# A change to a kernel

A Trainium2 kernel in raw Bass. Each change is traced through the code before it is run; then its result is given, and at the end why.

## The inputs

From the reference program:

~~~python
kernel_name = 'mk_rec_standalone_d1_rec_r8_666160'
_drawn_inputs = setup_inputs
def setup_inputs(seed: int=0):
    np.random.seed(seed)
    _w = jnp.asarray
    def _rec_inputs():
        import jax
        import jax.numpy as jnp
        _rk = jax.random.key(seed)
        r_x_ids = jax.random.randint(jax.random.fold_in(_rk, 1), (12500,), 0, 12500, jnp.int32)
        return r_x_ids
    r_x_ids = _rec_inputs()
    def _L0_rec_setup():
        import jax, jax.numpy as jnp
        import numpy as np
        N = 12500
        E = 400000
        D = 128
        NEG_SLOPE = 0.2
        def _spmm(row, col, vals, x):
            msg = vals[:, None] * x[col]
            return jax.ops.segment_sum(msg, row, num_segments=N)
        def _layer(x_prev, row, col, vals, W_a, b_a, W_b, b_b):
            h = _spmm(row, col, vals, x_prev)
            z = (h + x_prev) @ W_a.T + b_a + h * x_prev @ W_b.T + b_b
            return jnp.where(z >= 0, z, NEG_SLOPE * z)
        key = jax.random.key(seed)
        ks = jax.random.split(key, 16)
        x_ids = jnp.arange(N, dtype=jnp.int64) if jax.config.jax_enable_x64 else jnp.arange(N, dtype=jnp.int32)
        row = jax.random.randint(ks[0], (E,), 0, N)
        col = jax.random.randint(ks[1], (E,), 0, N)
        vals = jax.random.uniform(ks[2], (E,), dtype=jnp.float32)
        def xavier(k, shape):
            fan_in, fan_out = (shape[1], shape[0])
            limit = float(np.sqrt(6.0 / (fan_in + fan_out)))
            return jax.random.uniform(k, shape, jnp.float32, -limit, limit)
        emb = xavier(ks[3], (N, D))
        inp = {'x_ids': x_ids, 'row': row, 'col': col, 'vals': vals, 'emb': emb}
        names = ['W1_1', 'W1_2', 'W2_1', 'W2_2', 'W3_1', 'W3_2']
        for i, nm in enumerate(names):
            inp[nm] = xavier(ks[4 + i], (D, D))
            inp['b' + nm[1:]] = jnp.zeros((D,), jnp.float32)
        return inp
    _L0_rec_all = _L0_rec_setup()
    _L0_rec_in = {k: v for k, v in _L0_rec_all.items() if k in ('row', 'col', 'vals', 'emb', 'W1_1', 'b1_1', 'W1_2', 'b1_2', 'W2_1', 'b2_1', 'W2_2', 'b2_2', 'W3_1', 'b3_1', 'W3_2', 'b3_2')}
    del _L0_rec_all
    return {'r_x_ids': r_x_ids, 'L0_rec_row': _L0_rec_in['row'], 'L0_rec_col': _L0_rec_in['col'], 'L0_rec_vals': _L0_rec_in['vals'], 'L0_rec_emb': _L0_rec_in['emb'], 'L0_rec_W1_1': _L0_rec_in['W1_1'], 'L0_rec_b1_1': _L0_rec_in['b1_1'], 'L0_rec_W1_2': _L0_rec_in['W1_2'], 'L0_rec_b1_2': _L0_rec_in['b1_2'], 'L0_rec_W2_1': _L0_rec_in['W2_1'], 'L0_rec_b2_1': _L0_rec_in['b2_1'], 'L0_rec_W2_2': _L0_rec_in['W2_2'], 'L0_rec_b2_2': _L0_rec_in['b2_2'], 'L0_rec_W3_1': _L0_rec_in['W3_1'], 'L0_rec_b3_1': _L0_rec_in['b3_1'], 'L0_rec_W3_2': _L0_rec_in['W3_2'], 'L0_rec_b3_2': _L0_rec_in['b3_2']}
def setup_inputs(seed=0):
    import zlib
    import numpy as np
    out = dict(_drawn_inputs(seed))
    spreads = {'L0_rec_b1_1': (0.0, 0.1),
     'L0_rec_b1_2': (0.0, 0.1),
     'L0_rec_b2_1': (0.0, 0.1),
     'L0_rec_b2_2': (0.0, 0.1),
     'L0_rec_b3_1': (0.0, 2.0),
     'L0_rec_b3_2': (0.0, 2.0)}
    factors = {'L0_rec_W1_2': 64.0}
    for name, (base, spread) in spreads.items():
        noise = np.random.default_rng([zlib.crc32(name.encode()), seed]).standard_normal(out[name].shape)
        drawn = base * np.exp(spread * noise) if base else spread * noise
        out[name] = jnp.asarray(drawn.astype(out[name].dtype))
    for name, factor in factors.items():
        out[name] = (out[name] * factor).astype(out[name].dtype)
    return out
~~~

## The kernel

This version passes the check below. Parts that the changes do not touch are left out, as marked.

~~~python
from contextlib import ExitStack
import concourse.bass as bass
from concourse import mybir
F32 = mybir.dt.float32
BF16 = mybir.dt.bfloat16
I32 = mybir.dt.int32
ALU = mybir.AluOpType
ACT = mybir.ActivationFunctionType
AX = mybir.AxisListType
P = 128
N = 12500
E = 400000
D = 128
LAYERS = 3
SLOPE = 0.2
DMA = 16
BLK = 250
NB = N // BLK
HALF = BLK // 2
COLS = E // P
GRP = 5
RING = 4
STEP = GRP * RING
TILES = -(-(COLS + NB) // STEP) * STEP
# ... lines 25 to 36 stand in the diff
XOUT = XGROUPS // XR
ROUND = 12582912.0
def graph_layers(nc, ids, row, col, vals, emb, weights, biases, out):
    ctx = ExitStack()
    with ctx:
        def sb(name, shape, dt=F32):
# ... lines 43 to 105 stand in the diff
        LANE_BANKS = [(0, BANKL), (1, BANKL), (2, LANES - 2 * BANKL)]
        const_ready = sem("const_ready")
        edges_in = sem("edges_in")
        ids_in = sem("ids_in")
        w_in = sem("w_in")
        zero_filled = sem("zero_filled")
# ... lines 112 to 133 stand in the diff
        recs_in = sem("recs_in")
        x0_idx = sem("x0_idx")
        x0_got = [sem(f"x0_got{q}") for q in range(XR)]
        x0_turned = sem("x0_turned")
        x0_kept = sem("x0_kept")
        x0_stored = [sem(f"x0_stored{q}") for q in range(XR)]
# ... lines 140 to 146 left out
        prod_ready = sem("prod_ready")
        blk_zeroed = sem("blk_zeroed")
        zconst_ready = sem("zconst_ready")
        z_ready = sem("z_ready")
        low_ready = sem("low_ready")
        new_ready = sem("new_ready")
# ... lines 153 to 162 stand in the diff
            g = nc.gpsimd
# ... lines 164 to 177 stand in the diff
                   allow_small_or_imprecise_dtypes=True).then_inc(const_ready, 1)
            g.iota(iota_t[:, :], pattern=[[1, TAB // P]], base=0, channel_multiplier=TAB // P,
                   allow_small_or_imprecise_dtypes=True).then_inc(const_ready, 1)
            pool.sem_inc(hist_done, HISTCREDIT)
            pool.sem_inc(x0_kept, 1)
            pool.sem_inc(part_ready, READYCREDIT)
            pool.sem_inc(part_added, ADDCREDIT)
            def taken_up():
                pool.sem_inc(pool_groups, 1)
            with pool.Fori(0, XOUT) as j:
                for q in range(XR):
                    pool.wait_ge(x0_idx, j * XR + (q + 1))
                    taken_up()
                    for k in range(q * XG, q * XG + XG):
                        pool.indirect_dma_start(
                            out=xg[0:HALF, k, :], out_offset=None, in_=emb,
# ... lines 194 to 210 stand in the diff
                with pool.Fori(0, STEPS) as i:
                    for gr in range(RING):
                        pool.wait_ge(idx_ready, la * GROUPS + i * RING + (gr + 1))
                        taken_up()
                        for k in range(gr * GRP, gr * GRP + GRP):
                            pool.indirect_dma_start(
                                out=xg[:, k, :], out_offset=None, in_=x_now,
                                in_offset=bass.IndirectOffsetOnAxis(ap=idx[:, k:k + 1], axis=0),
                            ).then_inc(gathered[gr], DMA)
                pool.wait_ge(part_added, ADDCREDIT + la * TILES + TILES)
# ... lines 221 to 233 left out
        def _(sp):
# ... lines 235 to 238 left out
            for k, w in enumerate(weights):
                sp.dma_start(w_raw[:, k, :], w).then_inc(w_in, DMA)
            for k, b in enumerate(biases):
                sp.dma_start(bias[0:1, 1 + k % 2, k // 2, :], b.rearrange("(a d) -> a d", a=1)).then_inc(w_in, DMA)
            sp.wait_ge(zeros_ready, 1)
            fill = sorted_edges.rearrange("(p t) c -> p (t c)", p=P)
            for k in range(4):
                sp.dma_start(fill[:, k * ZW:(k + 1) * ZW], zeros[:, 0:ZW]).then_inc(zero_filled, DMA)
            x0_out = out.rearrange("(n k r) f -> n r k f", k=XG, r=HALF)
            x0_now = x_now.rearrange("(n k r) f -> n r k f", k=XG, r=HALF)
            with sp.Fori(0, XOUT) as j:
                for q in range(XR):
                    sp.wait_ge(x0_got[q], j * (XG * DMA) + XG * DMA)
                    sp.dma_start(x0_out[bass.ds(j * XR + q, 1), :, :, 0:D].rearrange("a r k f -> (a r) k f"),
# ... lines 253 to 265 stand in the diff
            with sp.Fori(0, LAYERS) as la:
                with sp.Fori(0, NB // 2) as j:
                    for q in range(2):
                        sp.wait_ge(new_ready, la * NB + j * 2 + (q + 1))
                        sp.dma_start(
                            new_out[bass.ds(j * 2 + q, 1), bass.ds(la + 1, 1), :, :, :].rearrange("a b r h d -> (a b r) h d"),
                            x_new[q]).then_inc(stored[q], DMA)
                        sp.dma_start(new_now[bass.ds(j * 2 + q, 1), :, :, :].rearrange("a r h d -> (a r) h d"),
                                     x_new[q]).then_inc(stored[q], DMA)
            for q in range(2):
                sp.wait_ge(stored[q], LAYERS * (NB // 2) * 2 * DMA)
        @block.scalar
        def _(act):
# ... lines 279 to 281 left out
            def x0_index(col0, q):
                s.activation(idx[0:HALF, q * XG:q * XG + XG], ids_t[:, col0], ACT.Copy).then_inc(x0_idx, 1)
            def x0_keep(n, count):
                act.wait_ge(x0_turned, count)
                s.activation(xT[:, bass.ds(n * (XG * HALF), XG * HALF)], ps[:, 3, 0:XG * HALF], ACT.Copy).then_inc(x0_kept, 1)
            for n in range(XR - 1):
                x0_index(slice(n * XG, n * XG + XG), n)
            x0_keep(0, 1)
            x0_index(slice((XR - 1) * XG, XR * XG), XR - 1)
            with act.Fori(0, XOUT - 1) as j:
                for q in range(XR):
                    x0_keep(j * XR + (q + 1), j * XR + (q + 2))
                    act.wait_ge(x0_stored[q], j * (2 * DMA) + 2 * DMA)
# ... lines 295 to 319 stand in the diff
                    for q in range(2):
                        act.wait_ge(z_ready, n + (q + 1))
                        if not first:
                            act.wait_ge(new_ready, n + (q - 1))
                        s.activation(low[q], zps[q], ACT.Copy, scale=SLOPE).then_inc(low_ready, 1)
                    if first:
                        act.wait_ge(zconst_ready, la + 1)
                    for q in range(2):
                        blk = bass.ds(j * (2 * BLK) + q * BLK, BLK)
                        s.activation(hT[:, blk], zero_blk, ACT.Copy).then_inc(blk_zeroed, 1)
# ... lines 330 to 337 left out
        def _(pe):
            t = nc.tensor
            pe.wait_ge(const_ready, CONSTS)
            pe.wait_ge(w_in, 4 * LAYERS * DMA)
            for k in range(2 * LAYERS):
                last = t.transpose(ps[:, 5 + k // 4, (k % 4) * D:(k % 4 + 1) * D], w_raw[:, k, :], ident[:, :])
            last.then_inc(w_turned, 1)
            pe.wait_ge(ids_float, 1)
            t.transpose(ps[0:HALF, 7, 0:N // HALF], ids_f[:, :], ident[0:N // HALF, 0:N // HALF]).then_inc(ids_turned, 1)
# ... lines 347 to 357 stand in the diff
            with pe.Fori(0, XOUT) as j:
                for q in range(XR):
                    for r in range(SR):
                        hist(j * (XR * SR) + (q * SR + r), r)
                    pe.wait_ge(x0_got[q], j * (XG * DMA) + XG * DMA)
                    pe.wait_ge(x0_kept, j * XR + (q + 1))
# ... lines 364 to 384 stand in the diff
                    for gr in range(RING):
                        n = la * GROUPS + i * RING
                        pe.wait_ge(gathered[gr], la * (STEPS * GRP * DMA) + i * (GRP * DMA) + GRP * DMA)
                        pe.wait_ge(sel_ready, n + (gr + 1))
                        pe.wait_ge(part_added, la * TILES + i * STEP + (gr + 1) * GRP)
                        for k in range(GRP):
                            last = t.matmul(part[(gr % 2) * GRP + k], xg[:, gr * GRP + k, :],
                                            sel[:, (gr % 2) * GRP + k, :], start=True, stop=True)
                        last.then_inc(part_ready, 1)
                def dense_pair(j, first):
                    n = la * NB + j * 2
                    for q in range(2):
# ... lines 397 to 400 left out
                        for h in range(2):
                            rows = slice(h * HALF, (h + 1) * HALF)
                            t.matmul(zps[q][:, h, :], sumT[q][:, rows], w_sb[:, bass.ds(la, 1), 0, :].rearrange("p a d -> p (a d)"), start=True, stop=False)
                            t.matmul(zps[q][:, h, :], prodT[q][:, rows], w_sb[:, bass.ds(la, 1), 1, :].rearrange("p a d -> p (a d)"), start=False, stop=False)
                            last = t.matmul(zps[q][:, h, :], ones_f[0:1, 0:HALF], bias[0:1, 0, bass.ds(la, 1), :].rearrange("p a d -> p (a d)"),
                                            start=False, stop=True)
                        last.then_inc(z_ready, 1)
                    for q in range(2):
# ... lines 409 to 411 left out
                        for h in range(2):
                            last = t.transpose(tps[q][:, h * HALF:(h + 1) * HALF], x_new[q][:, h, :], ident[0:HALF, 0:HALF])
# ... lines 414 to 418 left out
        def _(dve):
            v = nc.vector
            links = [0]
            def link(ins):
                links[0] += 1
                ins.then_inc(dve_link, 1)
                dve.wait_ge(dve_link, links[0])
            v.memset(zeros, 0.0).then_inc(zeros_ready, 1)
            dve.wait_ge(ids_in, DMA)
            v.tensor_copy(ids_f[:, :], ids_c[:, :]).then_inc(ids_float, 1)
# ... lines 429 to 437 stand in the diff
                                       block_of[:, bass.ds(it * LANES, LANES)][:, :, None].to_broadcast([P, LANES, NB]),
                                       iota_b[:, None, :].to_broadcast([P, LANES, NB]), ALU.is_equal)
            with dve.Fori(0, SOUT) as j:
                for r in range(SR):
                    dve.wait_ge(hist_done, j * SR + (r + 1))
                    one_hot(j * SR + r, r).then_inc(onehot_ready, 1)
            dve.wait_ge(w_turned, 1)
            wf = w_sb[:, :, :, :].rearrange("p l k d -> p (l k d)")
# ... lines 446 to 510 stand in the diff
                        _, offs = nc.values_load_multi_w_load_instructions(
                            table[0:1, bass.ds(t0 + gr * GRP, GRP)], engines=[mybir.EngineType.DVE],
                            min_val=0, max_val=N - BLK, skip_runtime_bounds_check_because="the table holds offsets of blocks")
                        dve.wait_ge(part_ready, la * GROUPS + i * RING + (READYCREDIT + gr + 1))
                        for k in range(GRP):
                            dve.wait_ge(part_added, la * TILES + i * STEP + (ADDCREDIT + gr * GRP + k))
                            blk = hT[:, bass.ds(offs[k], BLK)]
                            v.tensor_tensor(blk, blk, part[(gr % 2) * GRP + k], ALU.add).then_inc(part_added, 1)
                            if not (last_step and gr >= RING - 2):
                                built = select(t0, gr + 2, k)
# ... lines 521 to 564 left out
~~~

## The check

Each version is built for the chip and then run in the instruction-level simulator with its race detector on. The run must end, and the outputs must be finite and agree with the reference within bounds. A version can fail by a data race, a semaphore race, a deadlock, NaN or inf, wrong values, a read of memory that it has not written, or a refusal by the build. The simulator fills memory that was never written with NaN and refuses most reads of bytes that still belong to an earlier tile. The race detector takes semaphore waits and drains, with what follows from them, as order. Queue order serves between TensorE's matmuls and transposes, except in the row-tile case below; on another engine it does not order a compute instruction's write after an earlier compute instruction's read, whatever the distance. It also counts as data races, when nothing orders them, two engines on one PSUM bank and 32-partition quadrant, reads included; two matmuls from different row tiles of one tiling mode into one bank and quadrant; and two Pool instructions in which different Q7 cores both read or both write the same 16 partitions, the cores being counted from each operand's start partition. A wait on an engine's compute instruction covers its earlier compute instructions. Most reads of SBUF or PSUM bytes last written under another tensor's name are refused, padding included.

## Change 1, to the kernel above

~~~diff
--- before.py
+++ after.py
@@ -25,12 +25,22 @@
 STEPS = TILES // STEP
 GROUPS = TILES // GRP
 LANES = 25
-RANKS = COLS // LANES
+CHUNKS = COLS // LANES
 BANKL = 10
 SR = 5
-SOUT = RANKS // SR
+SOUT = CHUNKS // SR
+PAIRS = CHUNKS // 2
 OHW = LANES * NB
-TAB = -(-TILES // P) * P
+TABW = -(-TILES // P)
+TAB = TABW * P
+RUN = 8
+RUNS = 4
+SLOTS = RUN * RUNS
+assert LANES * P + NB * 2 * (RUN - 1) <= P * SLOTS
+DUMP = TAB * P // RUN
+PACK = 256.0
+QHI = 16.0
+OPW = LANES * P
 XG = 4
 XGROUPS = N // (HALF * XG)
 XR = RING * GRP // XG
@@ -43,63 +53,78 @@
             return ctx.enter_context(nc.sbuf_tensor(name, shape, dt))
         def sem(name):
             return ctx.enter_context(nc.semaphore(name))
-        sorted_edges = nc.dram_tensor("sorted_edges", [P * TILES, 3], F32, kind="Internal").ap()
+        sorted_edges = nc.dram_tensor("sorted_edges", [DUMP + RUNS * P, RUN * 2], F32, kind="Internal").ap()
+        chunk_places = nc.dram_tensor("chunk_places", [2, CHUNKS * NB], BF16, kind="Internal").ap()
         x_now = nc.dram_tensor("x_now", [N, D], F32, kind="Internal").ap()
         tile_offsets = nc.dram_tensor("tile_offsets", [P, TAB // P], I32, kind="Internal").ap()
         hT = sb("hT", [P, N])
         xT = sb("xT", [P, N])
-        recs = sb("recs", [P, TILES, 3])
+        recs = sb("recs", [P, 3, TAB])
         xg = sb("xg", [P, RING * GRP, D])
         sel = sb("sel", [P, 2 * GRP, BLK])
         oh_tab = sb("oh_tab", [P, TAB])
         ranked = sb("ranked", [P, OHW])
         idx = sb("idx", [P, RING * GRP], I32)
-        addr = sb("addr", [P, SR, LANES], I32)
+        run_idx = sb("run_idx", [P, 2, RUNS], I32)
+        run_tab = sb("run_tab", [P, RUNS, CHUNKS])
         place = sb("place", [P, 4, LANES])
-        stage = sb("stage", [P, SR, LANES, 3])
+        stage = sb("stage", [P, 2, SLOTS, 2])
+        first10 = sb("first10", [P, 2, NB], BF16)
         w_sb = sb("w_sb", [P, LAYERS, 2, D])
         bias = sb("bias", [1, 3, LAYERS, D])
         iota_w = sb("iota_w", [P, BLK])
         iota_b = sb("iota_b", [P, NB])
+        iota_p = sb("iota_p", [P, P])
+        iota_run = sb("iota_run", [P, RUNS * P])
         iota_t = sb("iota_t", [P, TAB // P])
         ident = sb("ident", [P, P])
-        ones_f = sb("ones_f", [1, P])
+        ones_f = sb("ones_f", [P, P])
+        before_f = sb("before_f", [P, P])
         ones_b = sb("ones_b", [P, P], BF16)
-        zero_b = sb("zero_b", [P, P], BF16)
+        to_row = sb("to_row", [P, 2 * CHUNKS - 1], BF16)
         before = sb("before", [P, P], BF16)
-        after = sb("after", [P, P], BF16)
         ids_c = sb("ids_c", [N // HALF, HALF], I32)
         ids_f = sb("ids_f", [N // HALF, HALF])
         ids_t = sb("ids_t", [HALF, N // HALF])
-        tot_b = sb("tot_b", [P, NB])
-        n_tiles = sb("n_tiles", [P, NB])
-        end_tile = sb("end_tile", [P, NB])
+        small = sb("small", [P, 14, NB + 1])
         tab_f = sb("tab_f", [P, TAB // P])
         tab_i = sb("tab_i", [P, TAB // P], I32)
+        places_hl = sb("places_hl", [CHUNKS, 2, NB], BF16)
         ps = ctx.enter_context(nc.psum_tensor("ps", [P, 8, 512], F32))
-        flat = recs[:, :, :].rearrange("p t c -> p (t c)")
+        flat = recs[:, :, :].rearrange("p c t -> p (c t)")
         raw_row = flat[:, 0:COLS].bitcast(I32)
         raw_col = flat[:, COLS:2 * COLS].bitcast(I32)
         raw_val = flat[:, 2 * COLS:3 * COLS]
-        rloc = flat[:, 0:COLS]
-        block_of = hT[:, 0:COLS]
-        w_raw = hT[:, 4000:4000 + 6 * D].rearrange("p (w d) -> p w d", d=D)
-        tot = hT[:, 5000:5000 + OHW].rearrange("p (b l) -> p b l", l=LANES)
-        scan_a = hT[:, 6500:6500 + OHW].rearrange("p (b l) -> p b l", l=LANES)
-        scan_b = hT[:, 8000:8000 + OHW].rearrange("p (b l) -> p b l", l=LANES)
-        base = hT[:, 9500:9500 + OHW].rearrange("p (b l) -> p b l", l=LANES)
-        base_l = hT[0:1, 11000:11000 + OHW]
+        packed = flat[:, 0:COLS]
+        hb = hT[:, :].bitcast(BF16)
+        block_of = hb[:, 0:COLS]
+        OP0 = (COLS + 1) // 2
+        to_part = [hT[:, OP0 + q * OPW:OP0 + (q + 1) * OPW].rearrange("p (l m) -> p l m", m=P) for q in range(2)]
+        QB0 = OP0 + 2 * OPW
+        places = hb[0:2, 2 * QB0:2 * QB0 + CHUNKS * NB]
+        W0 = QB0 + (CHUNKS * NB + 1) // 2
+        assert W0 + 6 * D <= N
+        w_raw = hT[:, W0:W0 + 6 * D].rearrange("p (w d) -> p w d", d=D)
+        counts = to_part[0].rearrange("p l m -> p (l m)")[0:CHUNKS, 0:OHW].rearrange("p (b l) -> p b l", l=LANES)
+        run_to = hT[0:CHUNKS, OP0 + OPW:OP0 + OPW + RUNS * P]
+        run_add = hT[0:CHUNKS, OP0 + OPW + RUNS * P:OP0 + OPW + 2 * RUNS * P]
+        unsorted = hT[:, 0:TABW * P * 2].rearrange("p (g l f) -> p g l f", l=P, f=2)
         zeros = sel[:, :, :].rearrange("p s w -> p (s w)")
-        ZW = TILES * 3 // 4
+        ZW = (DUMP + RUNS * P) * RUN * 2 // P // 4
         assert ZW <= 2 * GRP * BLK
-        oh = oh_tab[:, :].bitcast(BF16)[:, 0:SR * OHW].rearrange("p (r l b) -> p r l b", r=SR, b=NB)
+        ohb = oh_tab[:, :].bitcast(BF16)
+        oh = ohb[:, 0:SR * OHW].rearrange("p (r l b) -> p r l b", r=SR, b=NB)
+        SLOTW = LANES * SLOTS
+        in_slot = oh_tab[:, OHW:OHW + SLOTW].rearrange("p (l c) -> p l c", c=SLOTS)
+        moved = [m[:, 0:2 * SLOTW].rearrange("p (l f c) -> p l f c", f=2, c=SLOTS)
+                 for m in (zeros, xg[:, :, :].rearrange("p s d -> p (s d)"))]
         table = oh_tab[0:1, :].bitcast(I32)
         sumT = [sel[:, 0, :], sel[:, 1, :]]
         prodT = [sel[:, 2, :], sel[:, 3, :]]
         zero_blk = sel[:, 4, :]
         low = [xg[0:HALF, 0:2, :], xg[0:HALF, 2:4, :]]
         x_new = [xg[0:HALF, 4:6, :], xg[0:HALF, 6:8, :]]
-        acc = ps[:, 0:3, :]
+        acc = ps[0:CHUNKS, 0:3, :]
         part = [ps[:, 3 * g + k // 2, BLK * (k % 2):BLK * (k % 2 + 1)] for g in range(2) for k in range(GRP)]
         zps = [ps[0:HALF, q, 0:2 * D].rearrange("p (h d) -> p h d", h=2) for q in range(2)]
         tps = [ps[:, 2 + q, 0:BLK] for q in range(2)]
@@ -112,22 +137,35 @@
         zeros_ready = sem("zeros_ready")
         dve_link = sem("dve_link")
         rank_link = sem("rank_link")
-        counted = sem("counted")
+        sum_link = sem("sum_link")
+        slot_link = sem("slot_link")
         ids_float = sem("ids_float")
         ids_turned = sem("ids_turned")
         ids_ready = sem("ids_ready")
         w_turned = sem("w_turned")
         w_ready = sem("w_ready")
-        rloc_ready = sem("rloc_ready")
+        packed_ready = sem("packed_ready")
         onehot_ready = sem("onehot_ready")
         hist_done = sem("hist_done")
-        base_ready = sem("base_ready")
+        counts_ready = sem("counts_ready")
+        sums_ready = sem("sums_ready")
+        places_ready = sem("places_ready")
+        places_stored = sem("places_stored")
+        places_in = sem("places_in")
+        run_link = sem("run_link")
+        run_to_ready = sem("run_to_ready")
+        run_turned = sem("run_turned")
+        run_tab_ready = sem("run_tab_ready")
         onehot2_ready = sem("onehot2_ready")
         rank_ready = sem("rank_ready")
         rank_read = sem("rank_read")
-        addr_ready = sem("addr_ready")
+        moved_ready = sem("moved_ready")
+        ordered = sem("ordered")
         stage_ready = sem("stage_ready")
-        scattered = [sem(f"scattered{r}") for r in range(SR)]
+        scattered = [sem(f"scattered{q}") for q in range(2)]
+        turned = sem("turned")
+        turned_kept = [sem(f"turned_kept{f}") for f in range(2)]
+        col_ready = sem("col_ready")
         tab_ready = sem("tab_ready")
         tab_stored = sem("tab_stored")
         tab_in = sem("tab_in")
@@ -153,10 +191,18 @@
         new_turned = sem("new_turned")
         xT_ready = sem("xT_ready")
         stored = [sem(f"stored{q}") for q in range(2)]
-        CONSTS = 10
+        CONSTS = 13
         HISTCREDIT = SR
         READYCREDIT = RING
         ADDCREDIT = 2 * GRP
+        TURNS = [(f, g0, min(g0 + 4, TABW)) for g0 in range(0, TABW, 4) for f in range(2)]
+        def keep_turned(eng, copy, field, *how):
+            rows = recs[:, 2 * field, :].rearrange("p (t g) -> p g t", g=TABW)
+            for m, (f, g0, g1) in enumerate(TURNS):
+                if f == field:
+                    eng.wait_ge(turned, m + 1)
+                    copy(rows[:, g0:g1, :], ps[:, m % 8, 0:(g1 - g0) * P].rearrange("p (g t) -> p g t", t=P),
+                         *how).then_inc(turned_kept[f], 1)
         block = ctx.enter_context(nc.Block())
         @block.gpsimd
         def _(pool):
@@ -164,14 +210,19 @@
             g.memset(ident[:, :], 0.0).then_inc(const_ready, 1)
             g.memset(ones_f[:, :], 1.0).then_inc(const_ready, 1)
             g.memset(ones_b[:, :], 1.0).then_inc(const_ready, 1)
-            g.memset(zero_b[:, :], 0.0).then_inc(const_ready, 1)
+            g.memset(to_row[:, :], 0.0).then_inc(const_ready, 1)
             pool.wait_ge(const_ready, 4)
+            g.memset(to_row[:, CHUNKS - 1:CHUNKS], 1.0).then_inc(const_ready, 1)
+            g.affine_select(out=before_f[:, :], in_=ones_f[:, :], compare_op=ALU.is_gt, fill=0.0,
+                            base=0, pattern=[[1, P]], channel_multiplier=-1).then_inc(const_ready, 1)
             g.affine_select(out=ident[:, :], in_=ident[:, :], compare_op=ALU.not_equal, fill=1.0,
                             base=0, pattern=[[-1, P]], channel_multiplier=1).then_inc(const_ready, 1)
             g.affine_select(out=before[:, :], in_=ones_b[:, :], compare_op=ALU.is_gt, fill=0.0,
                             base=0, pattern=[[1, P]], channel_multiplier=-1).then_inc(const_ready, 1)
-            g.affine_select(out=after[:, :], in_=ones_b[:, :], compare_op=ALU.is_ge, fill=0.0,
-                            base=0, pattern=[[-1, P]], channel_multiplier=1).then_inc(const_ready, 1)
+            g.iota(iota_p[:, :], pattern=[[1, P]], base=0, channel_multiplier=0,
+                   allow_small_or_imprecise_dtypes=True).then_inc(const_ready, 1)
+            g.iota(iota_run[:, :], pattern=[[1, RUNS * P]], base=0, channel_multiplier=0,
+                   allow_small_or_imprecise_dtypes=True).then_inc(const_ready, 1)
             g.iota(iota_b[:, :], pattern=[[1, NB]], base=0, channel_multiplier=0,
                    allow_small_or_imprecise_dtypes=True).then_inc(const_ready, 1)
             g.iota(iota_w[:, :], pattern=[[1, BLK]], base=0, channel_multiplier=0,
@@ -194,17 +245,24 @@
                             in_offset=bass.IndirectOffsetOnAxis(ap=idx[0:HALF, k:k + 1], axis=0),
                         ).then_inc(x0_got[q], DMA)
             pool.wait_ge(zero_filled, 4 * DMA)
-            with pool.Fori(0, SOUT) as j:
-                for r in range(SR):
-                    pool.wait_ge(addr_ready, j * SR + (r + 1))
-                    pool.wait_ge(stage_ready, j * SR + (r + 1))
-                    taken_up()
-                    for k in range(LANES):
-                        pool.indirect_dma_start(
-                            out=sorted_edges,
-                            out_offset=bass.IndirectOffsetOnAxis(ap=addr[:, r, k:k + 1], axis=0),
-                            in_=stage[:, r, k, :], in_offset=None,
-                        ).then_inc(scattered[r], DMA)
+            def scatter(i, q, first):
+                pool.wait_ge(stage_ready, i * 2 + (q + 1))
+                if not (first and q == 0):
+                    pool.wait_ge(scattered[1 - q], i * (RUNS * DMA) + q * (RUNS * DMA))
+                taken_up()
+                for k in range(RUNS):
+                    pool.indirect_dma_start(
+                        out=sorted_edges,
+                        out_offset=bass.IndirectOffsetOnAxis(ap=run_idx[:, q, k:k + 1], axis=0),
+                        in_=stage[:, q, k * RUN:(k + 1) * RUN, :].rearrange("p c f -> p (c f)"), in_offset=None,
+                        compute_op=ALU.add,
+                    ).then_inc(scattered[q], DMA)
+            for q in range(2):
+                scatter(0, q, True)
+            with pool.Fori(1, PAIRS) as i:
+                for q in range(2):
+                    scatter(i, q, False)
+            scatter(PAIRS, 0, False)
             for q in range(XR):
                 pool.wait_ge(x0_stored[q], XOUT * 2 * DMA)
             with pool.Fori(0, LAYERS) as la:
@@ -253,13 +311,18 @@
                                  xg[0:HALF, q * XG:q * XG + XG, :]).then_inc(x0_stored[q], DMA)
                     sp.dma_start(x0_now[bass.ds(j * XR + q, 1), :, :, :].rearrange("a r k f -> (a r) k f"),
                                  xg[0:HALF, q * XG:q * XG + XG, :]).then_inc(x0_stored[q], DMA)
+            sp.wait_ge(places_ready, 1)
+            for k in range(2):
+                sp.dma_start(chunk_places[k, :].rearrange("(c b) -> c b", b=NB), places_hl[:, k, :]).then_inc(places_stored, DMA)
+            sp.wait_ge(places_stored, 2 * DMA)
+            sp.dma_start(places, chunk_places).then_inc(places_in, DMA)
             sp.wait_ge(tab_ready, 1)
             sp.dma_start(tile_offsets, tab_i[:, :]).then_inc(tab_stored, DMA)
             sp.wait_ge(tab_stored, DMA)
-            for r in range(SR):
-                sp.wait_ge(scattered[r], SOUT * LANES * DMA)
-            sp.dma_start(recs[:, :, :], sorted_edges.rearrange("(p t) c -> p t c", p=P)).then_inc(recs_in, DMA)
-            sp.wait_ge(counted, RANKS)
+            sp.wait_ge(scattered[0], (PAIRS + 1) * RUNS * DMA)
+            sp.wait_ge(scattered[1], PAIRS * RUNS * DMA)
+            sp.dma_start(unsorted.rearrange("p g l f -> p (g l f)"),
+                         sorted_edges[0:DUMP, :].rearrange("(p t) c -> p (t c)", p=P)).then_inc(recs_in, DMA)
             sp.dma_start(table, tile_offsets.rearrange("p t -> (p t)").rearrange("(a t) -> a t", a=1)).then_inc(tab_in, DMA)
             new_out = out.rearrange("(n h r) (l d) -> n l r h d", h=2, r=HALF, d=D)
             new_now = x_now.rearrange("(n h r) d -> n r h d", h=2, r=HALF)
@@ -295,25 +358,27 @@
                     x0_index(bass.ds(j * (XR * XG) + (XR + q) * XG, XG), q)
             for n in range(XGROUPS - XR + 1, XGROUPS):
                 x0_keep(n, n + 1)
-            act.wait_ge(edges_in, 3 * DMA)
-            act.wait_ge(rloc_ready, 1)
-            def stage_records(it, r):
-                c = bass.ds(it * LANES, LANES)
-                s.activation(stage[:, r, :, 0], raw_col[:, c], ACT.Copy)
-                s.activation(stage[:, r, :, 1], rloc[:, c], ACT.Copy)
-                s.activation(stage[:, r, :, 2], raw_val[:, c], ACT.Copy).then_inc(stage_ready, 1)
-            for r in range(SR):
-                stage_records(r, r)
-            with act.Fori(1, SOUT) as j:
-                for r in range(SR):
-                    act.wait_ge(scattered[r], j * (LANES * DMA))
-                    stage_records(j * SR + r, r)
-            act.wait_ge(recs_in, DMA)
+            act.wait_ge(run_tab_ready, 1)
+            def stage_chunk(i, q, first):
+                if not first:
+                    act.wait_ge(scattered[q], i * (RUNS * DMA))
+                s.activation(run_idx[:, q, :], run_tab[:, :, bass.ds(i * 2 + q, 1)].rearrange("p k a -> p (k a)"), ACT.Copy)
+                act.wait_ge(ordered, i * 2 + (q + 1))
+                s.activation(stage[:, q, :, :], ps[:, 6 + q, 0:2 * SLOTS].rearrange("p (f c) -> p c f", f=2),
+                             ACT.Copy).then_inc(stage_ready, 1)
+            for q in range(2):
+                stage_chunk(0, q, True)
+            with act.Fori(1, PAIRS) as i:
+                for q in range(2):
+                    stage_chunk(i, q, False)
+            stage_chunk(PAIRS, 0, False)
+            keep_turned(act, s.activation, 1, ACT.Copy)
+            act.wait_ge(col_ready, 1)
             with act.Fori(0, LAYERS) as la:
                 with act.Fori(0, STEPS) as i:
                     for gr in range(RING):
                         act.wait_ge(part_ready, la * GROUPS + i * RING + (gr + 1))
-                        s.activation(idx[:, gr * GRP:gr * GRP + GRP], recs[:, bass.ds(i * STEP + gr * GRP, GRP), 0],
+                        s.activation(idx[:, gr * GRP:gr * GRP + GRP], recs[:, 0, bass.ds(i * STEP + gr * GRP, GRP)],
                                      ACT.Copy).then_inc(idx_ready, 1)
                 def dense_pair(j, first):
                     n = la * NB + j * 2
@@ -347,11 +412,11 @@
             pe.wait_ge(zeros_ready, 1)
             zb = zeros.bitcast(BF16)
             for a, lanes in LANE_BANKS:
-                t.matmul(acc[:, a, 0:lanes * NB], zero_b[:, :], zb[:, 0:lanes * NB], start=True, stop=True)
+                t.matmul(acc[:, a, 0:lanes * NB], to_row[:, 0:CHUNKS], zb[:, 0:lanes * NB], start=True, stop=True)
             def hist(it, r):
                 pe.wait_ge(onehot_ready, it + 1)
                 for a, lanes in LANE_BANKS:
-                    last = t.matmul(acc[:, a, 0:lanes * NB], ones_b[:, :],
+                    last = t.matmul(acc[:, a, 0:lanes * NB], to_row[:, bass.ds(it * -1 + (CHUNKS - 1), CHUNKS)],
                                     oh[:, r, a * BANKL:a * BANKL + lanes, :].rearrange("p l b -> p (l b)"),
                                     start=False, stop=True, skip_group_check=True)
                 last.then_inc(hist_done, 1)
@@ -364,21 +429,61 @@
                     for k in range(XG):
                         last = t.transpose(ps[:, 3, k * HALF:(k + 1) * HALF], xg[0:HALF, q * XG + k, :], ident[0:HALF, 0:HALF])
                     last.then_inc(x0_turned, 1)
-            pe.wait_ge(base_ready, 1)
-            for a, lanes in LANE_BANKS:
-                t.matmul(acc[:, a, 0:lanes * NB], ones_f[0:1, :],
-                         base_l[:, a * BANKL * NB:(a * BANKL + lanes) * NB], start=True, stop=True)
-            with pe.Fori(0, SOUT) as j:
-                for r in range(SR):
-                    pe.wait_ge(onehot2_ready, j * SR + (r + 1))
-                    for stage_, lhs in enumerate((before, after)):
-                        if stage_:
-                            pe.wait_ge(rank_read, j * SR + (r + 1))
-                        for a, lanes in LANE_BANKS:
-                            last = t.matmul(acc[:, a, 0:lanes * NB], lhs[:, :],
-                                            oh[:, r, a * BANKL:a * BANKL + lanes, :].rearrange("p l b -> p (l b)"),
-                                            start=False, stop=True, skip_group_check=True)
-                        last.then_inc(counted if stage_ else rank_ready, 1)
+            pe.wait_ge(counts_ready, 1)
+            t.matmul(ps[:, 4, 0:NB], ones_f[0:CHUNKS, :], small[0:CHUNKS, 0, 0:NB], start=True, stop=True)
+            t.matmul(ps[0:CHUNKS, 5, 0:NB], before_f[0:CHUNKS, 0:CHUNKS], small[0:CHUNKS, 0, 0:NB],
+                     start=True, stop=True).then_inc(sums_ready, 1)
+            pe.wait_ge(run_to_ready, 1)
+            for k in range(RUNS):
+                last = t.transpose(ps[:, 7, k * CHUNKS:(k + 1) * CHUNKS],
+                                   run_to.rearrange("c (p k) -> c k p", k=RUNS)[:, k, :], ident[0:CHUNKS, 0:CHUNKS])
+            last.then_inc(run_turned, 1)
+            pe.wait_ge(places_in, DMA)
+            def rank(i, q, first):
+                n = i * 2 + q
+                pe.wait_ge(onehot2_ready, n + 1)
+                if not first:
+                    pe.wait_ge(rank_read, n - 1)
+                mm = lambda a, l0, l1, lhs, rhs, **kw: t.matmul(
+                    ps[:, 3 * q + a, (l0 - a * BANKL) * NB:(l1 - a * BANKL) * NB], lhs, rhs, skip_group_check=True, **kw)
+                spread = lambda src, k: src[:, None, :].to_broadcast([src.shape[0], k, NB])
+                for a, lanes in LANE_BANKS:
+                    l0, l1 = a * BANKL, a * BANKL + lanes
+                    mm(a, l0, l1, ones_b[0:2, :], spread(places[:, bass.ds(n * NB, NB)], lanes), start=True, stop=False)
+                    mm(a, l0, l1, before[:, :], oh[:, q, l0:l1, :].rearrange("p l b -> p (l b)"), start=False, stop=False)
+                    if a:
+                        mm(a, l0, l1, ones_b[:, :], spread(first10[:, q, :], lanes), start=False, stop=False)
+                    for src in range(BANKL if a else 0, l1 - 1):
+                        to = max(l0, src + 1)
+                        last = mm(a, to, l1, ones_b[:, :], spread(oh[:, q, src, :], l1 - to), start=False, stop=src == l1 - 2)
+                last.then_inc(rank_ready, 1)
+            def order(i, q, first):
+                n = i * 2 + q
+                pe.wait_ge(moved_ready, n + 1)
+                if not first:
+                    pe.wait_ge(stage_ready, n - 1)
+                for k in range(LANES):
+                    last = t.matmul(ps[:, 6 + q, 0:2 * SLOTS], to_part[q][:, k, :],
+                                    moved[q][:, k, :, :].rearrange("p f c -> p (f c)"), start=k == 0, stop=k == LANES - 1)
+                last.then_inc(ordered, 1)
+            rank(0, 0, True)
+            rank(0, 1, True)
+            order(0, 0, True)
+            rank(1, 0, False)
+            order(0, 1, True)
+            with pe.Fori(1, PAIRS) as i:
+                rank(i, 1, False)
+                order(i, 0, False)
+                rank(i + 1, 0, False)
+                order(i, 1, False)
+            order(PAIRS, 0, False)
+            pe.wait_ge(recs_in, DMA)
+            for m, (f, g0, g1) in enumerate(TURNS):
+                if m >= 8:
+                    pe.wait_ge(turned_kept[f], (m - 8) // 2 + 1)
+                for k in range(g0, g1):
+                    last = t.transpose(ps[:, m % 8, (k - g0) * P:(k - g0 + 1) * P], unsorted[:, k, :, f], ident[:, :])
+                last.then_inc(turned, 1)
             pe.wait_ge(w_ready, 1)
             with pe.Fori(0, LAYERS) as la:
                 with pe.Fori(0, STEPS) as i:
@@ -429,9 +534,11 @@
             dve.wait_ge(ids_turned, 1)
             v.tensor_copy(ids_t[:, :], ps[0:HALF, 7, 0:N // HALF]).then_inc(ids_ready, 1)
             dve.wait_ge(edges_in, 3 * DMA)
-            link(v.tensor_scalar(block_of, raw_row, -(BLK - 1) / 2, 1.0 / BLK, ALU.add, ALU.mult))
-            link(v.tensor_scalar(block_of, block_of, ROUND, -ROUND, ALU.add, ALU.add))
-            v.scalar_tensor_tensor(rloc, block_of, -float(BLK), raw_row, ALU.mult, ALU.add).then_inc(rloc_ready, 1)
+            exact = hT[:, OP0:OP0 + COLS]
+            link(v.tensor_scalar(exact, raw_row, -(BLK - 1) / 2, 1.0 / BLK, ALU.add, ALU.mult))
+            link(v.tensor_scalar(block_of, exact, ROUND, -ROUND, ALU.add, ALU.add))
+            link(v.scalar_tensor_tensor(packed, block_of, -float(BLK), raw_row, ALU.mult, ALU.add))
+            v.scalar_tensor_tensor(packed, raw_col, PACK, packed, ALU.mult, ALU.add).then_inc(packed_ready, 1)
             dve.wait_ge(const_ready, CONSTS)
             def one_hot(it, r):
                 return v.tensor_tensor(oh[:, r, :, :],
@@ -446,65 +553,120 @@
             v.tensor_copy(wf[:, 0:4 * D], ps[:, 5, 0:4 * D])
             v.tensor_copy(wf[:, 4 * D:6 * D], ps[:, 6, 0:2 * D])
             v.tensor_tensor(bias[0:1, 0, :, :], bias[0:1, 1, :, :], bias[0:1, 2, :, :], ALU.add).then_inc(w_ready, 1)
-            dve.wait_ge(hist_done, RANKS + SR)
-            v.tensor_copy(tot[:, :, 0:2 * BANKL].rearrange("p b (a l) -> p a l b", a=2),
+            names = "count sum_ before_ n_tiles end_tile ones cursor run0 phase n_runs end_run start_run at shift".split()
+            of = {name: small[0:CHUNKS, k, 0:NB] for k, name in enumerate(names)}
+            whole = {name: small[:, k, 0:NB] for k, name in enumerate(names)}
+            dve.wait_ge(hist_done, CHUNKS + SR)
+            v.tensor_copy(counts[:, :, 0:2 * BANKL].rearrange("p b (a l) -> p a l b", a=2),
                           acc[:, 0:2, 0:BANKL * NB].rearrange("p a (l b) -> p a l b", b=NB))
-            link(v.tensor_copy(tot[:, :, 2 * BANKL:LANES].rearrange("p b l -> p l b"),
+            link(v.tensor_copy(counts[:, :, 2 * BANKL:LANES].rearrange("p b l -> p l b"),
                                acc[:, 2, 0:(LANES - 2 * BANKL) * NB].rearrange("p (l b) -> p l b", b=NB)))
-            link(v.tensor_reduce(tot_b[:, :], tot, AX.X, ALU.add))
-            link(v.tensor_scalar(n_tiles[:, :], tot_b[:, :], (P - 1) / 2, 1.0 / P, ALU.add, ALU.mult))
-            link(v.tensor_scalar(n_tiles[:, :], n_tiles[:, :], ROUND, -ROUND, ALU.add, ALU.add))
-            link(v.memset(tot_b[:, :], 1.0))
-            link(v.tensor_tensor_scan(end_tile[:, :], tot_b[:, :], n_tiles[:, :], 0.0, ALU.mult, ALU.add))
-            link(v.memset(scan_a, 1.0))
-            v.memset(scan_a[:, :, 0:1], 0.0)
-            v.tensor_copy(scan_b[:, :, 1:LANES], tot[:, :, 0:LANES - 1])
-            link(v.tensor_tensor(tot_b[:, :], end_tile[:, :], n_tiles[:, :], ALU.subtract))
-            link(v.tensor_scalar(scan_b[:, :, 0], tot_b[:, :], float(P), None, ALU.mult))
-            link(v.tensor_tensor_scan(base.rearrange("p b l -> p (b l)"), scan_a.rearrange("p b l -> p (b l)"),
-                                      scan_b.rearrange("p b l -> p (b l)"), 0.0, ALU.mult, ALU.add))
-            v.tensor_copy(base_l.rearrange("p (l b) -> p b l", b=NB), base[0:1, :, :]).then_inc(base_ready, 1)
+            v.memset(whole["ones"], 1.0)
+            v.tensor_reduce(of["count"], counts, AX.X, ALU.add).then_inc(counts_ready, 1)
+            dve.wait_ge(sums_ready, 1)
+            link(v.tensor_scalar(whole["sum_"], ps[:, 4, 0:NB], (P - 1) / 2, 1.0 / P, ALU.add, ALU.mult))
+            link(v.tensor_scalar(whole["n_tiles"], whole["sum_"], ROUND, -ROUND, ALU.add, ALU.add))
+            link(v.tensor_tensor_scan(whole["end_tile"], whole["ones"], whole["n_tiles"], 0.0, ALU.mult, ALU.add))
+            link(v.tensor_tensor(whole["at"], whole["end_tile"], whole["n_tiles"], ALU.subtract))
+            link(v.scalar_tensor_tensor(of["cursor"], of["at"], float(P), ps[0:CHUNKS, 5, 0:NB], ALU.mult, ALU.add))
+            link(v.tensor_scalar(of["before_"], of["cursor"], -(RUN - 1) / 2, 1.0 / RUN, ALU.add, ALU.mult))
+            link(v.tensor_scalar(of["run0"], of["before_"], ROUND, -ROUND, ALU.add, ALU.add))
+            link(v.scalar_tensor_tensor(of["phase"], of["run0"], -float(RUN), of["cursor"], ALU.mult, ALU.add))
+            link(v.tensor_tensor(of["at"], of["phase"], of["count"], ALU.add))
+            link(v.tensor_scalar(of["before_"], of["at"], (RUN - 1) / 2, 1.0 / RUN, ALU.add, ALU.mult))
+            link(v.tensor_scalar(of["n_runs"], of["before_"], ROUND, -ROUND, ALU.add, ALU.add))
+            link(v.tensor_tensor_scan(of["end_run"], of["ones"], of["n_runs"], 0.0, ALU.mult, ALU.add))
+            link(v.tensor_tensor(of["start_run"], of["end_run"], of["n_runs"], ALU.subtract))
+            link(v.scalar_tensor_tensor(of["at"], of["start_run"], float(RUN), of["phase"], ALU.mult, ALU.add))
+            link(v.tensor_scalar(of["before_"], of["at"], -(QHI - 1) / 2, 1.0 / QHI, ALU.add, ALU.mult))
+            link(v.tensor_scalar(of["cursor"], of["before_"], ROUND, -ROUND, ALU.add, ALU.add))
+            v.tensor_scalar(places_hl[:, 0, :], of["cursor"], QHI, None, ALU.mult)
+            v.scalar_tensor_tensor(places_hl[:, 1, :], of["cursor"], -QHI, of["at"],
+                                   ALU.mult, ALU.add).then_inc(places_ready, 1)
+            link(v.tensor_tensor(of["shift"], of["run0"], of["start_run"], ALU.subtract))
+            step_at = small[0:CHUNKS, names.index("start_run"), :]
+            step_by = small[0:CHUNKS, names.index("sum_"), :]
+            v.tensor_copy(step_at[:, NB:NB + 1], of["end_run"][:, NB - 1:NB])
+            v.tensor_copy(step_by[:, 0:1], of["shift"][:, 0:1])
+            v.tensor_tensor(step_by[:, 1:NB], of["shift"][:, 1:NB], of["shift"][:, 0:NB - 1], ALU.subtract)
+            v.tensor_scalar(step_by[:, NB:NB + 1], of["shift"][:, NB - 1:NB], -1.0, float(DUMP), ALU.mult, ALU.add)
+            link(v.tensor_copy(run_to, iota_run[0:CHUNKS, :]))
+            with dve.Fori(0, NB + 1) as b:
+                v.tensor_scalar(run_add, iota_run[0:CHUNKS, :], step_at[:, bass.ds(b, 1)], step_by[:, bass.ds(b, 1)],
+                                ALU.is_ge, ALU.mult).then_inc(run_link, 1)
+                dve.wait_ge(run_link, b * 2 + 1)
+                v.tensor_tensor(run_to, run_to, run_add, ALU.add).then_inc(run_link, 1)
+                dve.wait_ge(run_link, b * 2 + 2)
+            v.engine_nop().then_inc(run_to_ready, 1)
             big = ranked[:, :].rearrange("p (t b) -> p t b", b=NB)
-            link(v.tensor_tensor(big, iota_t[:, :, None].to_broadcast([P, TAB // P, NB]),
-                                 end_tile[:, None, :].to_broadcast([P, TAB // P, NB]), ALU.is_ge))
+            link(v.tensor_tensor(big, iota_t[:, :, None].to_broadcast([P, TABW, NB]),
+                                 whole["end_tile"][:, None, :].to_broadcast([P, TABW, NB]), ALU.is_ge))
             link(v.tensor_reduce(tab_f[:, :], big, AX.X, ALU.add))
             v.tensor_scalar(tab_i[:, :], tab_f[:, :], float(NB - 1), float(BLK), ALU.min, ALU.mult).then_inc(tab_ready, 1)
-            step_links = [0]
-            def rank_step(it, r, j, first):
+            dve.wait_ge(run_turned, 1)
+            v.tensor_copy(run_tab[:, :, :].rearrange("p k c -> p (k c)"), ps[:, 7, 0:RUNS * CHUNKS]).then_inc(run_tab_ready, 1)
+            def one_hot_sum(n, q):
+                one_hot(n, q).then_inc(sum_link, 1)
+                dve.wait_ge(sum_link, n + 1)
+                v.tensor_reduce(first10[:, q, :], oh[:, q, 0:BANKL, :].rearrange("p l b -> p b l"),
+                                AX.X, ALU.add).then_inc(onehot2_ready, 1)
+            def chunk(i, q, first, more):
+                n = i * 2 + q
+                links_of = [0]
                 def chain(ins):
-                    step_links[0] += 1
+                    links_of[0] += 1
                     ins.then_inc(rank_link, 1)
-                    dve.wait_ge(rank_link, it * 4 + step_links[0])
-                step_links[0] = 0
-                dve.wait_ge(rank_ready, it + 1)
-                v.tensor_tensor(ranked[:, 0:2 * BANKL * NB].rearrange("p (a x) -> p a x", a=2), acc[:, 0:2, 0:BANKL * NB],
-                                oh[:, r, 0:2 * BANKL, :].rearrange("p (a l) b -> p a (l b)", a=2), ALU.mult)
-                v.tensor_tensor(ranked[:, 2 * BANKL * NB:OHW], acc[:, 2, 0:(LANES - 2 * BANKL) * NB],
-                                oh[:, r, 2 * BANKL:LANES, :].rearrange("p l b -> p (l b)"), ALU.mult).then_inc(rank_read, 1)
-                dve.wait_ge(rank_read, it + 1)
+                    dve.wait_ge(rank_link, n * 4 + links_of[0])
+                if more:
+                    one_hot_sum(n + 1, 1 - q)
+                dve.wait_ge(rank_ready, n + 1)
+                v.tensor_tensor(ranked[:, 0:2 * BANKL * NB].rearrange("p (a x) -> p a x", a=2),
+                                ps[:, 3 * q:3 * q + 2, 0:BANKL * NB],
+                                oh[:, q, 0:2 * BANKL, :].rearrange("p (a l) b -> p a (l b)", a=2), ALU.mult)
+                v.tensor_tensor(ranked[:, 2 * BANKL * NB:OHW], ps[:, 3 * q + 2, 0:(LANES - 2 * BANKL) * NB],
+                                oh[:, q, 2 * BANKL:LANES, :].rearrange("p l b -> p (l b)"), ALU.mult).then_inc(rank_read, 1)
+                dve.wait_ge(rank_read, n + 1)
                 chain(v.tensor_reduce(place[:, 0, :], ranked[:, :].rearrange("p (l b) -> p l b", b=NB), AX.X, ALU.add))
-                chain(v.tensor_scalar(place[:, 1, :], place[:, 0, :], -(P - 1) / 2, 1.0 / P, ALU.add, ALU.mult))
+                chain(v.tensor_scalar(place[:, 1, :], place[:, 0, :], -(SLOTS - 1) / 2, 1.0 / SLOTS, ALU.add, ALU.mult))
                 chain(v.tensor_scalar(place[:, 2, :], place[:, 1, :], ROUND, -ROUND, ALU.add, ALU.add))
-                chain(v.scalar_tensor_tensor(place[:, 3, :], place[:, 2, :], -float(P), place[:, 0, :], ALU.mult, ALU.add))
+                v.scalar_tensor_tensor(place[:, 3, :], place[:, 2, :], -float(SLOTS), place[:, 0, :],
+                                       ALU.mult, ALU.add).then_inc(slot_link, 1)
                 if not first:
-                    dve.wait_ge(scattered[r], j * (LANES * DMA))
-                v.scalar_tensor_tensor(addr[:, r, :], place[:, 3, :], float(TILES), place[:, 2, :],
-                                       ALU.mult, ALU.add).then_inc(addr_ready, 1)
-            def rank_round(j, first):
-                for r in range(SR):
-                    one_hot(j * SR + r, r).then_inc(onehot2_ready, 1)
-                    rank_step(j * SR + r, r, j, first)
-            rank_round(0, True)
-            with dve.Fori(1, SOUT) as j:
-                rank_round(j, False)
+                    dve.wait_ge(ordered, n - 1)
+                v.tensor_tensor(to_part[q], place[:, 2, :][:, :, None].to_broadcast([P, LANES, P]),
+                                iota_p[:, None, :].to_broadcast([P, LANES, P]), ALU.is_equal)
+                dve.wait_ge(slot_link, n + 1)
+                chain(v.tensor_tensor(in_slot, place[:, 3, :][:, :, None].to_broadcast([P, LANES, SLOTS]),
+                                      iota_p[:, None, 0:SLOTS].to_broadcast([P, LANES, SLOTS]), ALU.is_equal))
+                for f, field in enumerate((packed, raw_val)):
+                    last = v.tensor_tensor(moved[q][:, :, f, :], in_slot,
+                                           field[:, bass.ds(n * LANES, LANES)][:, :, None].to_broadcast([P, LANES, SLOTS]),
+                                           ALU.mult)
+                last.then_inc(moved_ready, 1)
+            one_hot_sum(0, 0)
+            for q in range(2):
+                chunk(0, q, True, True)
+            with dve.Fori(1, PAIRS) as i:
+                for q in range(2):
+                    chunk(i, q, False, True)
+            chunk(PAIRS, 0, False, False)
+            keep_turned(dve, v.tensor_copy, 0)
+            dve.wait_ge(turned_kept[0], len(TURNS) // 2)
+            link(v.tensor_scalar(recs[:, 1, :], recs[:, 0, :], -(PACK - 1) / 2, 1.0 / PACK, ALU.add, ALU.mult))
+            link(v.tensor_scalar(recs[:, 1, :], recs[:, 1, :], ROUND, -ROUND, ALU.add, ALU.add))
+            row_in = hT[:, 0:TAB]
+            link(v.scalar_tensor_tensor(row_in, recs[:, 1, :], -PACK, recs[:, 0, :], ALU.mult, ALU.add))
+            v.tensor_copy(recs[:, 0, :], recs[:, 1, :]).then_inc(col_ready, 1)
+            dve.wait_ge(col_ready, 1)
+            link(v.tensor_copy(recs[:, 1, :], row_in))
+            dve.wait_ge(turned_kept[1], len(TURNS) // 2)
             link(v.memset(hT[:, :], 0.0))
-            dve.wait_ge(recs_in, DMA)
             dve.wait_ge(tab_in, DMA)
             with dve.Fori(0, LAYERS) as la:
                 def select(t0, gr, k):
                     slot = (gr % 2) * GRP + k
                     at = bass.ds(t0 + (gr * GRP + k), 1)
-                    return v.tensor_scalar(sel[:, slot, :], iota_w[:, :], recs[:, at, 1], recs[:, at, 2],
+                    return v.tensor_scalar(sel[:, slot, :], iota_w[:, :], recs[:, 1, at], recs[:, 2, at],
                                            ALU.is_equal, ALU.mult)
                 def step(t0, i, last_step):
                     for gr in range(RING):
~~~

### Trace

1. Hunks in order.
- Constants: RANKS becomes CHUNKS; adds PAIRS, TABW, RUN, RUNS, SLOTS, DUMP, PACK, QHI, OPW.
- Buffers: `recs` is now [P, 3, TAB]. New views alias old storage: `to_part`, `places`, `counts`, `run_to`, `unsorted` in `hT`; `in_slot` in `oh_tab`; `moved[0]` in `zeros` (`sel`); `moved[1]` in `xg`. `acc` has CHUNKS partitions.
- Semaphores: `counted`, `rloc_ready`, `base_ready`, `addr_ready` go; `ordered`, `moved_ready`, `places_in`, `turned` and others come.
- Pool: three more constants; accumulating scatters of whole runs.
- SP: places round trip, `unsorted` load.
- ACT: `stage_chunk`, turned copies.
- PE: histogram rows, sums in banks 4 and 5, run transposes in bank 7, `rank` in banks 0-2 or 3-5, `order` in banks 6 and 7, final turns.
- DVE: packing, prefix sums, run table, `chunk`, unpacking.

2. Sizes. TILES = 159*20 = 3180, TABW = 25, TAB = 3200, CHUNKS = 125, PAIRS = 62, SLOTS = 32, DUMP = 51200. The assert gives 3200 + 700 = 3900 <= 4096. ZW = 51712*16/128/4 = 1616 <= 2500, and four fills cover 6464 columns per partition. OP0 = 1563, QB0 = 7963, W0 = 11088, ending at 11856 <= 12500. SBUF sums to about 198,400 bytes per partition, below the roughly 208 KiB that the Trainium skill's SBUF page gives as usable.

3. Constants. Four memsets, then `to_row` column, `before_f`, `ident`, `before`, `iota_p`, `iota_run`, `iota_b`, `iota_w`, `iota_t`: 13 increments, matching `CONSTS = 13`. The second `to_row` write follows `pool.wait_ge(const_ready, 4)`. This closes.

4. Histogram. For it = 0 the slice of `to_row` starts at 124, so its one sits in column 0; for it = 124 the slice starts at 0 and the one is in column 124. Counts land on row it. DVE waits `CHUNKS + SR` = 130, credit 5 included. Values agree.

5. Run table. `run0 = floor(cursor/8)`, since (c - 3.5)/8 rounded never ties; `n_runs` is the matching ceiling. Blocks start at multiples of 128, so blocks never share a run. Slots past `end_run` get r + DUMP, at most 51711, inside the DRAM tensor. Repeated indices within a DMA do not arise; adjacent chunks sharing a run are separated by `scattered[1 - q]`. `run_link` runs 2b+1, 2b+2 around each read and write. Closed.

6. Bank 5 and bank 7 before the rank. Sums overwrite bank 5 after `counts_ready`, behind DVE's `wf` copies. Run transposes overwrite bank 7 after `run_to_ready`, behind DVE's `ids_t` copy. Both have a DVE wait.

7. Bank 3: who last read it before `rank(0, 1, True)` writes `ps[:, 3 * q + a, ...]` with q = 1, a = 0? That is ACT's `x0_keep`, reading `ps[:, 3, 0:XG * HALF]`. XGROUPS = 25, XR = 5, XOUT = 5. Pool gives `x0_kept` one credit. PE's last wait is `j * XR + (q + 1)` = 25 at j = 4, q = 4: the credit plus 24 copies, groups 0 to 23. Group 24 is transposed after it, and ACT's read of it raises `x0_kept` to 26, for which PE never waits.

8. Can another chain carry ACT's last read to PE? After the x0 loop PE waits `counts_ready`, `run_to_ready`, `places_in`, `onehot2_ready`, all DVE or SP. From the histogram on, DVE's waits up to there, its own links apart, are `hist_done`, `w_turned`, `sums_ready` and `run_turned`, all PE but for Pool's credit in `hist_done`. SP waits `x0_got` and `places_ready`. The last `x0_index` precedes group 24, so `x0_idx` does not help. ACT's next increments are the `stage_ready` ones, and `rank` does not wait on those. `order` waits for `stage_ready` only when not first. The old code kept its rank in banks 0-2, so bank 3 was free of this. An ACT read and a PE write of bank 3 are left unordered. The PSUM page of the Trainium skill says two engines on one bank and quadrant are a collision that the hardware does not arbitrate.

9. `moved[0]` in `zeros`. SP's `sp.dma_start(fill[...], zeros[:, 0:ZW]).then_inc(zero_filled, DMA)` reads columns 0 to 1615. DVE in `chunk(0, 0)` writes `moved[0]`, columns 0 to 1599. Only Pool waits `zero_filled`, 4*16 = 64, before scattering. Does DVE learn of it? Its waits in chunk 0 are `rank_ready`, `rank_read` and links. SP issues the places DMA later and `places_in` reaches PE, but the Trainium skill's DMA page says a later DMA on fewer engines says nothing about an earlier one's other engines. The DMA read and the DVE write are unordered.

10. `moved[1]` in `xg`, columns 0 to 1599 of 2560. SP's last five groups of stores read `xg` and increment `x0_stored[q]`. ACT waits only for earlier rounds, j up to 3; Pool waits `XOUT * 2 * DMA`, but after its scatters. DVE's first write in `chunk(0, 1)` waits for neither. DVE has no wait of its own on `x0_stored` for this pair.

11. Later steady state. `order` for n waits `moved_ready` n+1 and `stage_ready` n-1; DVE waits `ordered` n-1 before rewriting `to_part`; ACT waits `scattered[q]` i*64. PE's sequence rank, order, rank keeps one chunk ahead and the last is n = 124; no wait cycle appears. Gathers for the table load wait on all scatters, which cover the last `oh_tab` reads.

12. Turns. 14 turns over 8 banks; m = 8 waits `turned_kept[0]` for 1, m = 13 waits `turned_kept[1]` for 3: the same bank's earlier copy. Tile p*25 + g matches `"p (t g) -> p g t"`. Values below 12500*256 = 3.2 million stay exact in fp32.

13. `first10` is a BF16 output of an add reduction. Its counts are at most 10, exact; whether the builder objects to the dtype is not shown, and the Trainium skill does not say.

14. Weighing: arithmetic and semaphore counts hold up, and no cycle is found. The bank 3 pair and the zero-fill pair lack an ordering wait on every schedule. A race detector that takes only waits and drains as order should report one of them, most likely the zero-fill source against `moved[0]` or bank 3. A builder objection to the BF16 sum is the lesser risk. The forecast is a data race.

Verdict before the run: it fails with a data race (chance of passing: 4 in 100).

### Result

The version was refused by the build.

~~~text
ValueError: Not accumulating in float32! This might be a precision bug. Fix or silence `with nc.allow_low_precision(reason=...):`
  line 724, in kernel: graph_layers(nc, *[aps[n] for n in _INS], [aps[w] for w, _ in _LAYERS], [aps[b] for _, b in _LAYERS], out)
  line 523, in graph_layers: @block.vector
  line 646, in _: one_hot_sum(0, 0)
  line 611, in one_hot_sum: v.tensor_reduce(first10[:, q, :], oh[:, q, 0:BANKL, :].rearrange("p l b -> p b l"),
~~~

## Trying a fix

Step 13 found it: `first10`, declared BF16, is the add reduction's output in `one_hot_sum(0, 0)`, which the builder refuses. The sums need float32, with `ones_f` as their matmul partner. The unordered pairs of steps 8 and 9 get waits on `x0_kept` and `zero_filled`, and step 10's pair one on `x0_stored`.

~~~diff
--- before.py
+++ after.py
@@ -70,5 +70,5 @@
         place = sb("place", [P, 4, LANES])
         stage = sb("stage", [P, 2, SLOTS, 2])
-        first10 = sb("first10", [P, 2, NB], BF16)
+        first10 = sb("first10", [P, 2, NB])
         w_sb = sb("w_sb", [P, LAYERS, 2, D])
         bias = sb("bias", [1, 3, LAYERS, D])
@@ -453,5 +453,5 @@
                     mm(a, l0, l1, before[:, :], oh[:, q, l0:l1, :].rearrange("p l b -> p (l b)"), start=False, stop=False)
                     if a:
-                        mm(a, l0, l1, ones_b[:, :], spread(first10[:, q, :], lanes), start=False, stop=False)
+                        mm(a, l0, l1, ones_f[:, :], spread(first10[:, q, :], lanes), start=False, stop=False)
                     for src in range(BANKL if a else 0, l1 - 1):
                         to = max(l0, src + 1)
@@ -467,4 +467,5 @@
                                     moved[q][:, k, :, :].rearrange("p f c -> p (f c)"), start=k == 0, stop=k == LANES - 1)
                 last.then_inc(ordered, 1)
+            pe.wait_ge(x0_kept, XGROUPS + 1)
             rank(0, 0, True)
             rank(0, 1, True)
@@ -644,4 +645,7 @@
                                            ALU.mult)
                 last.then_inc(moved_ready, 1)
+            dve.wait_ge(zero_filled, 4 * DMA)
+            for q in range(XR):
+                dve.wait_ge(x0_stored[q], XOUT * 2 * DMA)
             one_hot_sum(0, 0)
             for q in range(2):
~~~

The reduction now ends in float32, and both operands of its matmul are float32, adding to the same PSUM sums. `first10` grows by 200 bytes per partition, which fits. The new counts are 26, 64 and 160, all reached before the rank without needing it, so no cycle arises. The remaining risk is a later build refusal, such as of the broadcast operands in `spread`, or another race; a pass is more likely than not. Chance of passing: 66 in 100.

The patched version passed the check.

The run confirms that float32 sums pass the build, and that the version with all hunks passes the check; it was not run on a chip. The patch cures the fault for the check: the dtype itself changes. The three sets of waits were not tested alone. The message also names `nc.allow_low_precision`, so float32 is not the only way past this refusal. The patch orders more than it must: `chunk(0, 0)` needs only `zero_filled`, and `xg` is first written in `chunk(0, 1)`, yet both waits now precede `one_hot_sum(0, 0)`.

## Why change 1 failed

The build's rule decides: an add reduction must accumulate into float32 unless the code expressly allows low precision, and exact small counts do not exempt it. The rule comes from the message. Before the change the printed add reductions wrote `tot_b`, `tab_f` and `place[:, 0, :]`, all declared with the `F32` default; the changed version's other add reductions, into `of["count"]`, `tab_f` and `place[:, 0, :]`, write float32 too.

On a chip. The build refuses this version, so no program exists and nothing reaches a chip.

The trace in hindsight. Step 13 picked the right line and left open whether the builder objects; the rule itself is first shown by the message.

Step 14 went wrong. It called the builder objection "the lesser risk", ranked the unordered pairs above it and forecast a data race, though a refusal by the build comes before any race detector. The verdict was right that the version fails and wrong about how. Step 11 misnames the table load: it is one `sp.dma_start` into `table`, not gathers, and SP itself waits on both `scattered` semaphores before it.

The pairs of steps 7 to 9 follow from the printed waits: `ps` bank 3 against the last `x0_keep`, and `zeros` against the fill. No run showed them as races, since the build stopped first and the patched version orders both.

To carry over. When a change adds a `tensor_reduce` with `ALU.add`, look up the declared dtype of its output: a sum that does not accumulate in float32, such as one into BF16, is refused while building outside `nc.allow_low_precision`, even where the sums are exact. Settle such refusals before ranking races.
